# First full version: hand-synchronised causal attention with folded KV weights, a split-precision score path and a top-1 mixture of experts

A Trainium2 kernel in raw Bass, reviewed for correctness before it was run.

## The reference

~~~python
import numpy as np
import jax
import jax.numpy as jnp
def _softmax(x, axis=-1):
    return jax.nn.softmax(x, axis=axis)
def _gelu(x):
    return jax.nn.gelu(x, approximate=True)
def _silu(x):
    return jax.nn.silu(x)
def _sigmoid(x):
    return jax.nn.sigmoid(x)
def _layernorm(x, axis=-1, eps=1e-05):
    m = jnp.mean(x, axis=axis, keepdims=True)
    v = jnp.var(x, axis=axis, keepdims=True)
    return (x - m) / jnp.sqrt(v + eps)
def _scatter_add(tgt, idx, src, axis=0):
    return tgt.at[idx].add(src)
def _segment_sum(src, seg, n):
    return jax.ops.segment_sum(src, seg, n)
kernel_name = 'mk_prb_d1_jaxref_r8_12df89'
def setup_inputs(seed: int=0):
    np.random.seed(seed)
    _w = jnp.asarray
    def _L0_attn_setup():
        import jax, jax.numpy as jnp
        import numpy as np
        B, T, C = (64, 32, 128)
        N_HEAD, HEAD_SIZE, KV_RANK = (16, 64, 128)
        BLOCK_SIZE = 32
        key = jax.random.key(seed)
        ks = jax.random.split(key, 5)
        HD = N_HEAD * HEAD_SIZE
        def init(k, shape):
            fan_in = shape[0]
            bound = 1.0 / np.sqrt(fan_in)
            return jax.random.uniform(k, shape, jnp.float32, -bound, bound)
        return {'x': jax.random.normal(ks[0], (B, T, C), jnp.float32), 'w_kv_down': init(ks[1], (C, KV_RANK)), 'w_kv_up': init(ks[2], (KV_RANK, 2 * HD)), 'w_q': init(ks[3], (C, HD)), 'w_out': init(ks[4], (HD, C))}
    _L0_attn_in = _L0_attn_setup()
    def _L0_ffn_setup():
        import jax, jax.numpy as jnp
        import numpy as np
        B, T, D, E, H = (8, 256, 128, 8, 32)
        LN_EPS = 1e-05
        key = jax.random.key(seed)
        ks = jax.random.split(key, 4)
        return {'x': jax.random.normal(ks[0], (B, T, D), dtype=jnp.float32), 'Wg': jax.random.normal(ks[1], (E, D), dtype=jnp.float32) * 0.02, 'ln_scale': jnp.ones((E, D), dtype=jnp.float32), 'ln_bias': jnp.zeros((E, D), dtype=jnp.float32), 'W1': jax.random.normal(ks[2], (E, D, H), dtype=jnp.float32) * 0.02, 'b1': jnp.zeros((E, H), dtype=jnp.float32), 'W2': jax.random.normal(ks[3], (E, H, D), dtype=jnp.float32) * 0.02, 'b2': jnp.zeros((E, D), dtype=jnp.float32)}
    _L0_ffn_in = _L0_ffn_setup()
    _d = {'L0_attn_x': _L0_attn_in['x'], 'L0_attn_w_kv_down': _L0_attn_in['w_kv_down'], 'L0_attn_w_kv_up': _L0_attn_in['w_kv_up'], 'L0_attn_w_q': _L0_attn_in['w_q'], 'L0_attn_w_out': _L0_attn_in['w_out'], 'L0_ffn_Wg': _L0_ffn_in['Wg'], 'L0_ffn_ln_scale': _L0_ffn_in['ln_scale'], 'L0_ffn_ln_bias': _L0_ffn_in['ln_bias'], 'L0_ffn_W1': _L0_ffn_in['W1'], 'L0_ffn_b1': _L0_ffn_in['b1'], 'L0_ffn_W2': _L0_ffn_in['W2'], 'L0_ffn_b2': _L0_ffn_in['b2']}
    _x0 = _d['L0_attn_x']
    _d['L0_attn_x'] = jax.random.normal(jax.random.fold_in(jax.random.key(seed), 1), (4, 512, 128), dtype=_x0.dtype)
    del _x0
    return _d
def reference(L0_attn_x, L0_attn_w_kv_down, L0_attn_w_kv_up, L0_attn_w_q, L0_attn_w_out, L0_ffn_Wg, L0_ffn_ln_scale, L0_ffn_ln_bias, L0_ffn_W1, L0_ffn_b1, L0_ffn_W2, L0_ffn_b2):
    def _L0_attn_ref(x, w_kv_down, w_kv_up, w_q, w_out):
        import jax, jax.numpy as jnp
        import numpy as np
        B, T, C = (64, 32, 128)
        N_HEAD, HEAD_SIZE, KV_RANK = (16, 64, 128)
        BLOCK_SIZE = 32
        Bx, Tx, Cx = x.shape
        HD = N_HEAD * HEAD_SIZE
        latent_kv = x @ w_kv_down
        kv = latent_kv @ w_kv_up
        k, v = (kv[..., :HD], kv[..., HD:])
        k = k.reshape(Bx, Tx, N_HEAD, HEAD_SIZE)
        v = v.reshape(Bx, Tx, N_HEAD, HEAD_SIZE)
        q = (x @ w_q).reshape(Bx, Tx, N_HEAD, HEAD_SIZE)
        scale = HEAD_SIZE ** (-0.5)
        att = jnp.einsum('bqhd,bkhd->bhqk', q, k) * scale
        causal = jnp.tril(jnp.ones((Tx, Tx), dtype=bool))
        att = jnp.where(causal, att, -jnp.inf)
        att = jax.nn.softmax(att, axis=-1)
        y = jnp.einsum('bhqk,bkhd->bqhd', att, v)
        y = y.reshape(Bx, Tx, HD)
        return y @ w_out
    def _L0_ffn_ref(x, Wg, ln_scale, ln_bias, W1, b1, W2, b2):
        import jax, jax.numpy as jnp
        import numpy as np
        B, T, D, E, H = (8, 256, 128, 8, 32)
        LN_EPS = 1e-05
        Bs, Ts, Ds = x.shape
        xt = x.reshape(Bs * Ts, Ds)
        logits = xt @ Wg.T
        top1 = jnp.argmax(logits, axis=-1)
        mu = jnp.mean(xt, axis=-1, keepdims=True)
        var = jnp.mean(jnp.square(xt - mu), axis=-1, keepdims=True)
        xhat = (xt - mu) * jax.lax.rsqrt(var + LN_EPS)
        n_experts = Wg.shape[0]
        def body(y, p):
            s_e, b_e, w1, bb1, w2, bb2, eid = p
            h = jax.nn.gelu((xhat * s_e + b_e) @ w1 + bb1, approximate=False)
            out = h @ w2 + bb2
            mask = (top1 == eid)[:, None].astype(out.dtype)
            return (y + mask * out, None)
        y0 = jnp.zeros_like(xt)
        y, _ = jax.lax.scan(body, y0, (ln_scale, ln_bias, W1, b1, W2, b2, jnp.arange(n_experts)))
        return y.reshape(Bs, Ts, Ds)
    x = L0_attn_x
    xn = _layernorm(x, axis=-1)
    x = x + _L0_attn_ref(xn, L0_attn_w_kv_down, L0_attn_w_kv_up, L0_attn_w_q, L0_attn_w_out) + _L0_ffn_ref(xn, L0_ffn_Wg, L0_ffn_ln_scale, L0_ffn_ln_bias, L0_ffn_W1, L0_ffn_b1, L0_ffn_W2, L0_ffn_b2)
    return x
_drawn_inputs = setup_inputs
def setup_inputs(seed=0):
    import zlib
    import numpy as np
    out = dict(_drawn_inputs(seed))
    spreads = {'L0_ffn_ln_scale': (1.0, 0.6),
     'L0_ffn_ln_bias': (0.0, 0.8),
     'L0_ffn_b1': (0.0, 0.8),
     'L0_ffn_b2': (0.0, 0.1)}
    factors = {'L0_attn_w_q': 8.0, 'L0_ffn_W1': 4.001, 'L0_ffn_W2': 3.646}
    for name, (base, spread) in spreads.items():
        noise = np.random.default_rng([zlib.crc32(name.encode()), seed]).standard_normal(out[name].shape)
        drawn = base * np.exp(spread * noise) if base else spread * noise
        out[name] = jnp.asarray(drawn.astype(out[name].dtype))
    for name, factor in factors.items():
        out[name] = (out[name] * factor).astype(out[name].dtype)
    return out
~~~

## The kernel

A first version; none has passed the check yet.

The kernel computes layer norm, 16-head causal attention and a top-1 expert FFN in one raw program, with every dependency carried by explicit semaphores. The KV down and up projections are folded into one weight, and the Q/K/V projections and scores run as float32r high and low parts that keep near-fp32 accuracy. Heads go two at a time through a pipeline in which scores of unit u, maxima of u+1, projections up to u+2 and the value product of u-1 share eight PSUM banks. The row maximum is subtracted inside the score matmul through constant -1/64 rows, and setup data lives inside `yT` until attention overwrites it.

~~~python
import concourse.bass as bass
from concourse import mybir
from contextlib import ExitStack
F32 = mybir.dt.float32
F32R = mybir.dt.float32r
BF16 = mybir.dt.bfloat16
ALU = mybir.AluOpType
ACT = mybir.ActivationFunctionType
P = 128
NEG = -1.0e30
LN_EPS = 1e-5
def attention_and_experts(nc, x, w_kv_down, w_kv_up, w_q, w_out, wg, ln_scale, ln_bias, w1, b1, w2, b2, out):
    B, T, C = x.shape
    HD = w_q.shape[1]
    E, _, HID = w1.shape
    DH = 64
    PAIRS = HD // P
    TT = T // P
    NT = B * TT
    TOK = B * T
    G = E * HID // P
    EG = E // G
    UNITS = PAIRS * B
    SCALE = float(DH) ** -0.5
    assert C == P and T == 512 and w_kv_down.shape[1] == P and B == 4
    with ExitStack() as ctx:
        def sb(name, shape, dt=F32):
            return ctx.enter_context(nc.sbuf_tensor(name, shape, dt))
        def bank(name):
            return ctx.enter_context(nc.psum_tensor(name, [P, 512], F32))
        def sem(name):
            return ctx.enter_context(nc.semaphore(name))
        yT = sb("yT", [P, PAIRS, TOK])
        xn = yT[:, 7, :].rearrange("p (t c) -> p t c", c=C)
        xhat = yT[:, 6, :].rearrange("p (t c) -> p t c", c=C)
        xnT = yT[:, 5, :]
        xhatT = yT[:, 4, :]
        kv_up = yT[:, 3, :]
        wq_raw = yT[:, 2, 0:HD]
        w1_sb, w1s, w1b = (yT[:, 2, HD + n * E * HID:HD + (n + 1) * E * HID].rearrange("p (e h) -> p e h", e=E)
                           for n in range(3))
        x_sb = yT[:, 1, :].rearrange("p (t c) -> p t c", c=C)
        mask_new = yT[0:E, 0, :]
        wd, wdT = yT[:, 2, TOK - 2 * P:TOK - P], yT[:, 2, TOK - P:TOK]
        xh = sb("xh", [P, TOK], F32R)
        xl = sb("xl", [P, TOK], F32R)
        w_all = sb("w_all", [P, PAIRS, 6, P], F32R)
        w_qk = sb("w_qk", [P, 4, P], F32R)
        w_v = sb("w_v", [P, 2, P], F32R)
        gT = sb("gT", [P, G, TOK])
        mask_kept = nc.dram_tensor("mask_kept", [E, TOK], F32).ap()
        w2_sb = sb("w2_sb", [P, G, C])
        b2_sb = sb("b2_sb", [E, C])
        rows8 = sb("rows8", [E, 3, C])
        cols8 = sb("cols8", [P, 3, E])
        b1_rows = sb("b1_rows", [G, P])
        bias_h = sb("bias_h", [P, G])
        ident = sb("ident", [P, P])
        identb = sb("identb", [P, P], BF16)
        neg_kq = sb("neg_kq", [P, P], BF16)
        neg_qk = sb("neg_qk", [P, 512])
        ones = sb("ones", [P, DH])
        ones_r = sb("ones_r", [P, P], F32R)
        expand = sb("expand", [E, E * HID])
        order = sb("order", [P, E])
        stats = sb("stats", [P, NT, 6])
        mv = sb("mv", [P, NT, 2])
        nrm = sb("nrm", [P, 4, NT])
        logit = sb("logit", [P, NT, E])
        pick = sb("pick", [P, NT, E])
        best = sb("best", [P, 2, NT])
        QS = [[sb(f"QS{i}{h}", [P, 512], F32R) for h in range(2)] for i in range(2)]
        KD = [[sb(f"KD{i}{h}", [P, 512], F32R) for h in range(2)] for i in range(2)]
        KL = [[sb(f"KL{i}{h}", [P, 512], F32R) for h in range(2)] for i in range(2)]
        QM = [[sb(f"QM{i}{h}", [P, 512], F32R) for h in range(2)] for i in range(2)]
        PR = [[sb(f"PR{i}{h}", [P, 1280]) for h in range(2)] for i in range(2)]
        PS = [[sb(f"PS{i}{h}", [P, 384]) for h in range(2)] for i in range(2)]
        VS = [sb(f"VS{i}", [P, 512]) for i in range(4)]
        DG = [sb(f"DG{h}", [P, TT, P], F32R) for h in range(2)]
        mx = [sb(f"mx{h}", [P, TT]) for h in range(2)]
        scratch = sb("scratch", [P, 512])
        rden = sb("rden", [P, 512])
        wout_sb = PR[0][1][:, 0:PAIRS * C].rearrange("p (r c) -> p r c", c=C)
        x_again = [PR[0][0][:, 0:512], PR[0][0][:, 512:1024], VS[2][:], VS[0][:]]
        res = [VS[1], scratch]
        maskT = xl[0:E, :].bitcast(F32)
        st_a, st_b, st_c = bank("st_a"), bank("st_b"), bank("st_c")
        bd, be = bank("bd"), bank("be")
        bq, bk = bank("bq"), bank("bk")
        by = bank("by")
        d_x = [sem(f"d_x{b}") for b in range(B)]
        d_wd = sem("d_wd")
        d_kv = sem("d_kv")
        d_wq = sem("d_wq")
        d_small = sem("d_small")
        d_late = sem("d_late")
        d_mask = sem("d_mask")
        d_xa = [sem(f"d_xa{b}") for b in range(B)]
        d_wqk = sem("d_wqk")
        d_wv = sem("d_wv")
        d_out = [sem(f"d_out{i}") for i in range(2)]
        g_const = sem("g_const")
        g_step = sem("g_step")
        v_step = sem("v_step")
        p_wdT = sem("p_wdT")
        v_wdT = sem("v_wdT")
        p_fold = sem("p_fold")
        a_fold = sem("a_fold")
        v_fold = sem("v_fold")
        v_var = sem("v_var")
        a_std = sem("a_std")
        v_xn = sem("v_xn")
        p_xnT = sem("p_xnT")
        a_xnT = sem("a_xnT")
        v_xnT = sem("v_xnT")
        v_xhat = sem("v_xhat")
        p_xhatT = sem("p_xhatT")
        v_xhatT = sem("v_xhatT")
        p_rows = sem("p_rows")
        v_cols = sem("v_cols")
        p_bias = sem("p_bias")
        v_bias = sem("v_bias")
        p_logit = sem("p_logit")
        v_mask = sem("v_mask")
        p_hid = sem("p_hid")
        a_hid = sem("a_hid")
        p_maskT = sem("p_maskT")
        v_maskT = sem("v_maskT")
        p_exp = sem("p_exp")
        v_gm = sem("v_gm")
        s_q, s_k, s_v = sem("s_q"), sem("s_k"), sem("s_v")
        a_q, a_k, a_v = sem("a_q"), sem("a_k"), sem("a_v")
        v_q, v_k = sem("v_q"), sem("v_k")
        s_x, v_x = sem("s_x"), sem("v_x")
        v_turn = sem("v_turn")
        g_d, s_m, a_m = sem("g_d"), sem("s_m"), sem("a_m")
        s_st, a_e = sem("s_st"), sem("a_e")
        g_s1 = sem("g_s1")
        g_s = sem("g_s")
        s_y, s_l = sem("s_y"), sem("s_l")
        v_r, v_n = sem("v_r"), sem("v_n")
        s_o, v_o = sem("s_o"), sem("v_o")
        x_v = x.rearrange("b (j p) c -> p (b j) c", p=P)
        out_v = out.rearrange("b (j p) c -> p (b j) c", p=P)
        block = ctx.enter_context(nc.Block())
        tbank = [st_a, st_b, st_c, by]
        mbank = [bd, be, bq, bk]
        @block.sync
        def _(sp):
            sp.dma_start(wd, w_kv_down).then_inc(d_wd, 16)
            for b in range(B):
                sp.dma_start(x_sb[:, b * TT:(b + 1) * TT, :], x_v[:, b * TT:(b + 1) * TT, :]).then_inc(d_x[b], 16)
            sp.dma_start(kv_up, w_kv_up).then_inc(d_kv, 16)
            sp.dma_start(wq_raw, w_q).then_inc(d_wq, 16)
            sp.dma_start(rows8[:, 0, :], wg).then_inc(d_small, 16)
            sp.dma_start(rows8[:, 1, :], ln_scale).then_inc(d_small, 16)
            sp.dma_start(rows8[:, 2, :], ln_bias).then_inc(d_small, 16)
            sp.dma_start(b1_rows[:], b1.rearrange("(g e) h -> g (e h)", g=G)).then_inc(d_small, 16)
            sp.dma_start(w1_sb, w1.rearrange("e d h -> d e h")).then_inc(d_small, 16)
            sp.dma_start(w2_sb[:], w2.rearrange("(g e) h c -> (e h) g c", g=G)).then_inc(d_late, 16)
            sp.dma_start(b2_sb[:], b2).then_inc(d_late, 16)
            sp.wait_ge(v_maskT, B)
            sp.dma_start(mask_kept, mask_new).then_inc(d_mask, 16)
            sp.wait_ge(a_fold, 5)
            sp.wait_ge(v_fold, 5)
            sp.dma_start(w_qk[:].bitcast(F32), w_all[:, 0, 0:4, :].bitcast(F32)).then_inc(d_wqk, 16)
            sp.dma_start(w_v[:].bitcast(F32), w_all[:, 0, 4:6, :].bitcast(F32)).then_inc(d_wv, 16)
            sp.wait_ge(d_mask, 16)
            with sp.Fori(1, PAIRS) as p:
                sp.wait_ge(s_k, B * p)
                sp.dma_start(w_qk[:].bitcast(F32), w_all[:, p, 0:4, :].bitcast(F32)).then_inc(d_wqk, 16)
                sp.wait_ge(s_v, B * p)
                sp.dma_start(w_v[:].bitcast(F32), w_all[:, p, 4:6, :].bitcast(F32)).then_inc(d_wv, 16)
            sp.wait_ge(s_l, UNITS - 1)
            sp.dma_start(wout_sb, w_out.rearrange("(r p) c -> p r c", p=P)).then_inc(d_late, 16)
            sp.dma_start(maskT, mask_kept).then_inc(d_late, 16)
            for b in range(B):
                sp.dma_start(x_again[b].rearrange("p (t c) -> p t c", c=C), x_v[:, b * TT:(b + 1) * TT, :]).then_inc(d_xa[b], 16)
            for b in range(B):
                sp.wait_ge(v_o, b + 1)
                sp.dma_start(out_v[:, b * TT:(b + 1) * TT, :],
                             res[b % 2][:].rearrange("p (t c) -> p t c", c=C)).then_inc(d_out[b % 2], 16)
            for i in range(2):
                sp.wait_ge(d_out[i], 16 * B // 2)
        @block.gpsimd
        def _(pool):
            done = [0]
            def ordered(ins):
                done[0] += 1
                ins.then_inc(g_step, 1)
                pool.wait_ge(g_step, done[0])
            ordered(nc.gpsimd.memset(ident[:], 0.0))
            nc.gpsimd.affine_select(out=ident[:], in_=ident[:], compare_op=ALU.not_equal, fill=1.0, base=0,
                                    pattern=[[-1, P]], channel_multiplier=1).then_inc(g_const, 1)
            ordered(nc.gpsimd.memset(identb[:], 0.0))
            nc.gpsimd.affine_select(out=identb[:], in_=identb[:], compare_op=ALU.not_equal, fill=1.0, base=0,
                                    pattern=[[-1, P]], channel_multiplier=1).then_inc(g_const, 1)
            ordered(nc.gpsimd.memset(neg_kq[:], 0.0))
            nc.gpsimd.affine_select(out=neg_kq[:], in_=neg_kq[:], compare_op=ALU.is_ge, fill=NEG, base=0,
                                    pattern=[[1, P]], channel_multiplier=-1).then_inc(g_const, 1)
            ordered(nc.gpsimd.memset(neg_qk[:], 0.0))
            nc.gpsimd.affine_select(out=neg_qk[:, 384:512], in_=neg_qk[:, 384:512], compare_op=ALU.is_ge,
                                    fill=NEG, base=0, pattern=[[-1, P]], channel_multiplier=1).then_inc(g_const, 1)
            ordered(nc.gpsimd.memset(expand[:], 0.0))
            nc.gpsimd.affine_select(out=expand[:].rearrange("e (f h) -> e f h", f=E),
                                    in_=expand[:].rearrange("e (f h) -> e f h", f=E),
                                    compare_op=ALU.not_equal, fill=1.0, base=0,
                                    pattern=[[-1, E], [0, HID]], channel_multiplier=1).then_inc(g_const, 1)
            nc.gpsimd.memset(ones[:], 1.0)
            nc.gpsimd.memset(ones_r[:].bitcast(F32), 1.0)
            for e in range(E):
                last = nc.gpsimd.memset(order[:, e:e + 1], float(E - e))
            ordered(last)
            for i in range(2):
                ordered(nc.gpsimd.memset(KL[i][0][DH:P, :].bitcast(F32), -1.0 / DH))
                last = nc.gpsimd.memset(KL[i][1][0:DH, :].bitcast(F32), -1.0 / DH)
                if i == 0:
                    ordered(last)
            last.then_inc(g_const, 1)
            pool.wait_ge(g_const, 6)
            nsum = [0]
            def diagonal(u, h):
                pool.wait_ge(v_x, 3 * (2 * u + h + 1))
                nc.gpsimd.tensor_tensor(DG[h][:], ident[:].unsqueeze(1).to_broadcast([P, TT, P]),
                                        mx[h][:].unsqueeze(2).to_broadcast([P, TT, P]),
                                        ALU.mult).then_inc(g_d, 1)
            def sums(u, i, h):
                pr, ps = PR[i][h], PS[i][h]
                pool.wait_ge(a_e, 3 * (2 * u + h + 1))
                base = 2 * (2 * u + h)
                nc.gpsimd.tensor_tensor(ps[:, 0:384], pr[:, 128:512], pr[:, 512:896], ALU.add).then_inc(g_s1, 1)
                pool.wait_ge(g_s1, base + 1)
                nc.gpsimd.tensor_tensor(ps[:, 128:384], ps[:, 128:384], pr[:, 1024:1280], ALU.add).then_inc(g_s1, 1)
                pool.wait_ge(g_s1, base + 2)
                nc.gpsimd.tensor_tensor(ps[:, 256:384], ps[:, 256:384], pr[:, 896:1024], ALU.add).then_inc(g_s, 1)
            def step(u, i, first=False, last=False):
                if not first:
                    sums(u, i, 0)
                    sums(u, i, 1)
                if not last:
                    diagonal(u + 1, 0)
                    diagonal(u + 1, 1)
            step(-1, 1, first=True)
            for b in range(B):
                step(b, b % 2)
            with pool.Fori(1, PAIRS - 1) as p:
                for b in range(B):
                    step(B * p + b, b % 2)
            for b in range(B):
                step(B * (PAIRS - 1) + b, b % 2, last=b == B - 1)
        @block.scalar
        def _(act):
            for n in range(4):
                act.wait_ge(p_fold, n + 1)
                o = (2, 4)[n // 2]
                dst = w_all[:, 4 * (n % 2):4 * (n % 2) + 4, o, :]
                nc.scalar.activation(dst, mbank[n][:].rearrange("p (r c) -> p r c", c=P), ACT.Copy).then_inc(a_fold, 1)
            act.wait_ge(d_wq, 16)
            nc.scalar.activation(w_all[:, :, 0, :], wq_raw.rearrange("p (r c) -> p r c", c=P), ACT.Copy,
                                 scale=SCALE).then_inc(a_fold, 1)
            for k in range(2):
                act.wait_ge(v_var, k + 1)
                nc.scalar.activation(nrm[:, 1, :], nrm[:, 0, :], ACT.Sqrt).then_inc(a_std, 1)
                if k == 0:
                    for b in range(B):
                        act.wait_ge(p_xnT, b + 1)
                        nc.scalar.activation(xh[:, b * T:(b + 1) * T], tbank[b][:], ACT.Copy).then_inc(a_xnT, 1)
            act.wait_ge(v_bias, 1)
            for n in range(G * B):
                g, b = n // B, n % B
                act.wait_ge(p_hid, n + 1)
                nc.scalar.activation(gT[:, g, b * T:(b + 1) * T], mbank[n % 4][:], ACT.Gelu,
                                     bias=bias_h[:, g:g + 1]).then_inc(a_hid, 1)
            def high_parts(u, i):
                act.wait_ge(s_q, u + 1)
                nc.scalar.activation(QS[i][0][0:DH, :], bq[0:DH, :], ACT.Copy)
                nc.scalar.activation(QS[i][1][DH:P, :], bq[DH:P, :], ACT.Copy).then_inc(a_q, 1)
            def high_keys(u, i):
                act.wait_ge(s_k, u + 1)
                nc.scalar.activation(KD[i][0][0:DH, :], bk[0:DH, :], ACT.Copy)
                nc.scalar.activation(KD[i][0][DH:P, :], bk[0:DH, :], ACT.Copy)
                nc.scalar.activation(KD[i][1][0:DH, :], bk[DH:P, :], ACT.Copy)
                nc.scalar.activation(KD[i][1][DH:P, :], bk[DH:P, :], ACT.Copy).then_inc(a_k, 1)
            def values(u, s):
                act.wait_ge(s_v, u + 1)
                nc.scalar.activation(VS[s][:], by[:], ACT.Copy).then_inc(a_v, 1)
            def max_rows(u, i, h):
                act.wait_ge(s_m, 2 * u + h + 1)
                rows = slice(DH, P) if h == 0 else slice(0, DH)
                nc.scalar.activation(QM[i][h][rows, :], (be, bd)[h][rows, :], ACT.Copy).then_inc(a_m, 1)
            def exps(u, i, h):
                for n, (src, c0, w) in enumerate(((st_a, 0, 512), (st_b, 512, 512), (st_c, 1024, 256))):
                    act.wait_ge(s_st, 3 * (2 * u + h) + n + 1)
                    nc.scalar.activation(PR[i][h][:, c0:c0 + w], src[:, 0:w], ACT.Exp).then_inc(a_e, 1)
            def step(u, b, first=False, more=True, far=True):
                i = b % 2
                if not first:
                    exps(u, i, 0)
                if more:
                    values(u + 1, (b + 1) % 4)
                if not first:
                    exps(u, i, 1)
                if far:
                    high_parts(u + 2, i)
                if more:
                    max_rows(u + 1, 1 - i, 0)
                if far:
                    high_keys(u + 2, i)
                if more:
                    max_rows(u + 1, 1 - i, 1)
            high_parts(0, 0)
            high_keys(0, 0)
            step(-1, 3, first=True)
            for b in range(B):
                step(b, b)
            with act.Fori(1, PAIRS - 1) as p:
                for b in range(B):
                    step(B * p + b, b)
            for b in range(B):
                step(B * (PAIRS - 1) + b, b, more=b < B - 1, far=b < B - 2)
        @block.vector
        def _(dve):
            done = [0]
            def ordered(ins):
                done[0] += 1
                ins.then_inc(v_step, 1)
                dve.wait_ge(v_step, done[0])
            dve.wait_ge(g_const, 6)
            def layer_norm(k, src, dst, signal):
                for t in range(NT):
                    if k == 0 and t % TT == 0:
                        dve.wait_ge(d_x[t // TT], 16)
                    last = nc.vector.bn_stats(stats[:, t, :], src[:, t, :])
                ordered(last)
                for t in range(NT):
                    last = nc.vector.bn_aggr(mv[:, t, :], stats[:, t, :])
                ordered(last)
                var, r, t2 = nrm[:, 0, :], nrm[:, 2, :], nrm[:, 3, :]
                nc.vector.tensor_scalar(var, mv[:, :, 1], LN_EPS, None, ALU.add).then_inc(v_var, 1)
                dve.wait_ge(a_std, k + 1)
                ordered(nc.vector.reciprocal(r, nrm[:, 1, :]))
                ordered(nc.vector.tensor_tensor(t2, r, r, ALU.mult))
                ordered(nc.vector.tensor_tensor(t2, t2, var, ALU.mult))
                ordered(nc.vector.tensor_scalar(t2, t2, -0.5, 1.5, ALU.mult, ALU.add))
                ordered(nc.vector.tensor_tensor(r, r, t2, ALU.mult))
                for t in range(NT):
                    last = nc.vector.tensor_scalar(dst[:, t, :], src[:, t, :], mv[:, t, 0:1], nrm[:, 2, t:t + 1],
                                                   ALU.subtract, ALU.mult)
                    if t == NT - 1:
                        last.then_inc(signal, 1)
                dve.wait_ge(signal, 1)
            dve.wait_ge(p_wdT, 1)
            nc.vector.tensor_copy(wdT, by[:, 0:P]).then_inc(v_wdT, 1)
            layer_norm(0, x_sb, xn, v_xn)
            for n in range(4):
                dve.wait_ge(a_fold, n + 1)
                o = (2, 4)[n // 2]
                rs = slice(4 * (n % 2), 4 * (n % 2) + 4)
                nc.vector.tensor_tensor(w_all[:, rs, o + 1, :], mbank[n][:].rearrange("p (r c) -> p r c", c=P),
                                        w_all[:, rs, o, :].bitcast(F32), ALU.subtract).then_inc(v_fold, 1)
            dve.wait_ge(a_fold, 5)
            nc.vector.scalar_tensor_tensor(out=w_all[:, :, 1, :], in0=wq_raw.rearrange("p (r c) -> p r c", c=P),
                                           scalar=SCALE, in1=w_all[:, :, 0, :].bitcast(F32), op0=ALU.mult,
                                           op1=ALU.subtract).then_inc(v_fold, 1)
            for b in range(B):
                c = slice(b * T, (b + 1) * T)
                dve.wait_ge(a_xnT, b + 1)
                nc.vector.tensor_tensor(xl[:, c], tbank[b][:], xh[:, c].bitcast(F32), ALU.subtract)
                nc.vector.tensor_copy(xnT[:, c], tbank[b][:]).then_inc(v_xnT, 1)
            layer_norm(1, xn, xhat, v_xhat)
            dve.wait_ge(p_rows, 1)
            nc.vector.tensor_copy(cols8[:].rearrange("p a e -> p (a e)"), mbank[0][:, 0:3 * E]).then_inc(v_cols, 1)
            dve.wait_ge(v_cols, 1)
            dve.wait_ge(d_small, 16 * 5)
            nc.vector.tensor_tensor(w1s, w1_sb, cols8[:, 1, :].unsqueeze(2).to_broadcast([P, E, HID]), ALU.mult)
            nc.vector.tensor_tensor(w1b, w1_sb, cols8[:, 2, :].unsqueeze(2).to_broadcast([P, E, HID]),
                                    ALU.mult).then_inc(v_cols, 1)
            for b in range(B):
                dve.wait_ge(p_xhatT, b + 1)
                nc.vector.tensor_copy(xhatT[:, b * T:(b + 1) * T], tbank[b][:]).then_inc(v_xhatT, 1)
            dve.wait_ge(p_bias, 1)
            nc.vector.tensor_copy(bias_h[:], mbank[1][:, 0:G]).then_inc(v_bias, 1)
            dve.wait_ge(p_logit, 1)
            ordered(nc.vector.tensor_copy(logit[:].rearrange("p t e -> p (t e)"), mbank[2][:, 0:NT * E]))
            ordered(nc.vector.tensor_reduce(best[:, 0, :], logit[:], mybir.AxisListType.X, ALU.max))
            ordered(nc.vector.tensor_tensor(pick[:], logit[:], best[:, 0, :].unsqueeze(2).to_broadcast([P, NT, E]),
                                            ALU.is_ge))
            ordered(nc.vector.tensor_tensor(pick[:], pick[:], order[:].unsqueeze(1).to_broadcast([P, NT, E]),
                                            ALU.mult))
            ordered(nc.vector.tensor_reduce(best[:, 1, :], pick[:], mybir.AxisListType.X, ALU.max))
            nc.vector.tensor_tensor(pick[:], pick[:], best[:, 1, :].unsqueeze(2).to_broadcast([P, NT, E]),
                                    ALU.is_ge).then_inc(v_mask, 1)
            for b in range(B):
                dve.wait_ge(p_maskT, b + 1)
                nc.vector.tensor_copy(mask_new[:, b * T:(b + 1) * T], tbank[b][0:E, :]).then_inc(v_maskT, 1)
            for n in range(G * B):
                g, b = n // B, n % B
                dve.wait_ge(p_exp, n + 1)
                dve.wait_ge(a_hid, n + 1)
                c = gT[:, g, b * T:(b + 1) * T]
                nc.vector.tensor_tensor(c, tbank[n % 4][:], c, ALU.mult).then_inc(v_gm, 1)
            def low_parts(u, i):
                dve.wait_ge(a_q, u + 1)
                for h in range(2):
                    own = slice(0, DH) if h == 0 else slice(DH, P)
                    other = slice(DH, P) if h == 0 else slice(0, DH)
                    nc.vector.tensor_tensor(QS[i][h][other, :], bq[own, :], QS[i][h][own, :].bitcast(F32),
                                            ALU.subtract)
                    last = nc.vector.tensor_copy(QM[i][h][own, :], QS[i][h][own, :].bitcast(F32))
                last.then_inc(v_q, 1)
            def low_keys(u, i):
                dve.wait_ge(a_k, u + 1)
                for h in range(2):
                    own = slice(0, DH) if h == 0 else slice(DH, P)
                    last = nc.vector.tensor_tensor(KL[i][h][own, :], bk[own, :], KD[i][h][own, :].bitcast(F32),
                                                   ALU.subtract)
                last.then_inc(v_k, 1)
            def maxima(u, h):
                base = 3 * (2 * u + h)
                for n, parts in enumerate((((bd, 0, 3),), ((be, 0, 2), (be, 384, 0)), ((bd, 0, 1),))):
                    dve.wait_ge(s_x, base + n + 1)
                    dve.sem_inc(v_turn, 1)
                    for src, c0, j in parts:
                        w = P * (j + 1)
                        last = nc.vector.tensor_tensor_reduce(
                            out=src[:, c0:c0 + w], in0=src[:, c0:c0 + w], in1=neg_qk[:, 512 - w:512], scale=1.0,
                            scalar=-3.0e38, op0=ALU.add, op1=ALU.max, accum_out=mx[h][:, j:j + 1])
                    last.then_inc(v_x, 1)
            dve.wait_ge(d_mask, 16)
            def normalise(u, p, b):
                dve.wait_ge(s_l, u + 1)
                nc.vector.reciprocal(rden[:], bk[:]).then_inc(v_r, 1)
                dve.wait_ge(v_r, u + 1)
                dve.wait_ge(s_y, u + 1)
                nc.vector.tensor_tensor(yT[:, p, b * T:(b + 1) * T], by[:], rden[:], ALU.mult).then_inc(v_n, 1)
            def step(u, p, b, first=False, norm=True, more=True, far=True):
                i = b % 2
                if more:
                    maxima(u + 1, 0)
                    maxima(u + 1, 1)
                if norm:
                    normalise(u - 1, p if b else p - 1, (b - 1) % B)
                if far:
                    low_parts(u + 2, i)
                    low_keys(u + 2, i)
            low_parts(0, 0)
            low_keys(0, 0)
            step(-1, 0, 3, norm=False)
            for b in range(B):
                step(b, 0, b, norm=b > 0)
            with dve.Fori(1, PAIRS - 1) as p:
                for b in range(B):
                    step(B * p + b, p, b)
            for b in range(B):
                step(B * (PAIRS - 1) + b, PAIRS - 1, b, more=b < B - 1, far=b < B - 2)
            normalise(UNITS - 1, PAIRS - 1, B - 1)
            for b in range(B):
                dve.wait_ge(s_o, b + 1)
                if b >= 2:
                    dve.wait_ge(d_out[b % 2], 16)
                dve.wait_ge(d_xa[b], 16)
                nc.vector.tensor_tensor(res[b % 2][:], tbank[b][:], x_again[b], ALU.add).then_inc(v_o, 1)
        @block.tensor
        def _(pe):
            mm = nc.tensor.matmul
            pe.wait_ge(g_const, 6)
            pe.wait_ge(d_wd, 16)
            nc.tensor.transpose(by[:, 0:P], wd, ident[:]).then_inc(p_wdT, 1)
            pe.wait_ge(v_wdT, 1)
            pe.wait_ge(d_kv, 16)
            for n in range(4):
                mm(mbank[n][:], wdT, kv_up[:, n * 512:(n + 1) * 512], start=True, stop=True).then_inc(p_fold, 1)
            pe.wait_ge(v_xn, 1)
            for b in range(B):
                for j in range(TT):
                    last = nc.tensor.transpose(tbank[b][:, j * P:(j + 1) * P], xn[:, b * TT + j, :], ident[:])
                last.then_inc(p_xnT, 1)
            pe.wait_ge(v_fold, 4)
            pe.wait_ge(d_small, 16 * 5)
            for a in range(3):
                last = nc.tensor.transpose(mbank[0][:, a * E:(a + 1) * E], rows8[:, a, :], ident[0:E, 0:E])
            last.then_inc(p_rows, 1)
            pe.wait_ge(v_cols, 1)
            pe.wait_ge(v_xnT, B)
            for t in range(NT):
                last = mm(mbank[2][:, t * E:(t + 1) * E], xnT[:, t * P:(t + 1) * P], cols8[:, 0, :], start=True, stop=True)
            last.then_inc(p_logit, 1)
            pe.wait_ge(v_xhat, 1)
            for b in range(B):
                for j in range(TT):
                    last = nc.tensor.transpose(tbank[b][:, j * P:(j + 1) * P], xhat[:, b * TT + j, :], ident[:])
                last.then_inc(p_xhatT, 1)
            pe.wait_ge(v_cols, 2)
            for g in range(G):
                mm(mbank[1][:, g:g + 1], w1b.rearrange("p e h -> p (e h)")[:, g * P:(g + 1) * P],
                   ones[:, 0:1], start=True, stop=False)
                last = mm(mbank[1][:, g:g + 1], b1_rows[:], ident[0:G, g:g + 1], start=False, stop=True)
            last.then_inc(p_bias, 1)
            pe.wait_ge(v_bias, 1)
            pe.wait_ge(v_mask, 1)
            for n in range(G * B):
                g, b = n // B, n % B
                if g == 0:
                    pe.wait_ge(v_xhatT, b + 1)
                if n >= 4:
                    pe.wait_ge(a_hid, n - 3)
                mm(mbank[n % 4][:], w1s.rearrange("p e h -> p (e h)")[:, g * P:(g + 1) * P],
                   xhatT[:, b * T:(b + 1) * T], start=True, stop=True).then_inc(p_hid, 1)
            for b in range(B):
                for j in range(TT):
                    last = nc.tensor.transpose(tbank[b][0:E, j * P:(j + 1) * P], pick[:, b * TT + j, :], ident[:])
                last.then_inc(p_maskT, 1)
            for n in range(G * B):
                g, b = n // B, n % B
                if n < B:
                    pe.wait_ge(v_maskT, B)
                else:
                    pe.wait_ge(v_gm, n - 3)
                mm(tbank[n % 4][:], expand[:, g * P:(g + 1) * P], mask_new[:, b * T:(b + 1) * T],
                   start=True, stop=True).then_inc(p_exp, 1)
            pe.wait_ge(v_gm, G * B)
            pe.wait_ge(a_hid, G * B)
            def project_q(p, b):
                c = slice(b * T, (b + 1) * T)
                for n, (w, xx) in enumerate(((0, xh), (0, xl), (1, xh))):
                    last = mm(bq[:], w_qk[:, w, :], xx[:, c], start=n == 0, stop=n == 2)
                last.then_inc(s_q, 1)
            def project_k(p, b):
                c = slice(b * T, (b + 1) * T)
                for n, (w, xx) in enumerate(((2, xh), (2, xl), (3, xh))):
                    last = mm(bk[:], w_qk[:, w, :], xx[:, c], start=n == 0, stop=n == 2)
                last.then_inc(s_k, 1)
            def project_v(b):
                for j in range(TT):
                    c = slice(b * T + j * P, b * T + (j + 1) * P)
                    for n, (xx, w) in enumerate(((xh, 0), (xh, 1), (xl, 0))):
                        last = mm(by[:, j * P:(j + 1) * P], xx[:, c], w_v[:, w, :], start=n == 0, stop=n == 2)
                last.then_inc(s_v, 1)
            def score_piece(i, h, dst, parts):
                for c0, j in parts:
                    w = T - P * j
                    k = slice(j * P, (j + 1) * P)
                    mm(dst[:, c0:c0 + w], KD[i][h][:, k], QS[i][h][:, T - w:T], start=True, stop=False)
                    mm(dst[:, c0:c0 + w], KL[i][h][:, k], QM[i][h][:, T - w:T], start=False, stop=False)
                    last = mm(dst[:, c0:c0 + P], identb[:], neg_kq[:], start=False, stop=True)
                last.then_inc(s_st, 1)
            def all_scores(u, i, h):
                pe.wait_ge(a_m, 2 * u + h + 1)
                for n, (dst, parts) in enumerate(((st_a, ((0, 0),)), (st_b, ((0, 1), (384, 3))), (st_c, ((0, 2),)))):
                    s = 3 * (2 * u + h) + n - 2
                    if not isinstance(s, int) or s > 0:
                        pe.wait_ge(a_e, s)
                    score_piece(i, h, dst, parts)
            def max_piece(i, h, dst, parts):
                for c0, j in parts:
                    w = P * (j + 1)
                    last = mm(dst[:, c0:c0 + w], QS[i][h][:, j * P:(j + 1) * P], KD[i][h][:, 0:w], start=True, stop=True)
                last.then_inc(s_x, 1)
            def pv(b, j):
                i, s = b % 2, b % 4
                w = T - P * j
                c0 = (0, 512, 1024, 896)[j]
                for h in range(2):
                    last = mm(by[h * DH:(h + 1) * DH, P * j:T], VS[s][:, j * P + h * DH:j * P + (h + 1) * DH],
                              PR[i][h][:, c0:c0 + w], start=j == 0, stop=j == TT - 1)
                if j == TT - 1:
                    last.then_inc(s_y, 1)
            def denominators(b):
                i = b % 2
                for h in range(2):
                    mm(bk[h * DH:(h + 1) * DH, 0:P], ones[:], PR[i][h][:, 0:P], start=True, stop=True)
                    last = mm(bk[h * DH:(h + 1) * DH, P:T], ones[:], PS[i][h][:], start=True, stop=True)
                last.then_inc(s_l, 1)
            def spread_max(h):
                mm((be, bd)[h][:], ones_r[:], DG[h][:].rearrange("p t c -> p (t c)"), start=True, stop=True).then_inc(s_m, 1)
            def step(u, p, b, first=False, prev=True, more=True, far=True):
                i = b % 2
                nb, fb, pb = (b + 1) % B, (b + 2) % B, (b - 1) % B
                np_ = p if b < B - 1 else p + 1
                fp = p if b < B - 2 else p + 1
                if not first:
                    all_scores(u, i, 0)
                if more:
                    pe.wait_ge(d_wv, 16 * (np_ + 1))
                    if not first and (prev and not (isinstance(u, int) and u < 2)):
                        pe.wait_ge(v_n, u - 1)
                    project_v(nb)
                if not first:
                    all_scores(u, i, 1)
                if more:
                    pe.wait_ge(v_q, u + 2)
                    pe.wait_ge(v_k, u + 2)
                    if not first:
                        pe.wait_ge(a_m, 2 * u + 2)
                    max_piece(1 - i, 0, bd, ((0, 3),))
                    max_piece(1 - i, 0, be, ((0, 2), (384, 0)))
                if prev:
                    if more:
                        pe.wait_ge(a_v, u + 2)
                    else:
                        pe.wait_ge(v_n, u - 1)
                        pe.wait_ge(v_r, u - 1)
                    pe.wait_ge(a_e, 6 * u)
                    pv(pb, 0)
                if more:
                    pe.wait_ge(v_x, 6 * (u + 1) + 1)
                    max_piece(1 - i, 0, bd, ((0, 1),))
                if prev:
                    pv(pb, 1)
                if more:
                    pe.wait_ge(v_x, 6 * (u + 1) + 3)
                    max_piece(1 - i, 1, bd, ((0, 3),))
                    max_piece(1 - i, 1, be, ((0, 2), (384, 0)))
                if prev:
                    pv(pb, 2)
                    pv(pb, 3)
                if more:
                    pe.wait_ge(v_x, 6 * (u + 1) + 4)
                    max_piece(1 - i, 1, bd, ((0, 1),))
                if prev:
                    pe.wait_ge(g_s, 2 * u)
                    denominators(pb)
                if far:
                    pe.wait_ge(d_wqk, 16 * (fp + 1))
                    pe.wait_ge(v_q, u + 2)
                    project_q(fp, fb)
                if more:
                    pe.wait_ge(g_d, 2 * (u + 1) + 1)
                    pe.wait_ge(v_x, 6 * (u + 1) + 5)
                    spread_max(0)
                if far:
                    if prev:
                        pe.wait_ge(v_r, u)
                    project_k(fp, fb)
                if more:
                    pe.wait_ge(g_d, 2 * (u + 1) + 2)
                    pe.wait_ge(v_x, 6 * (u + 1) + 6)
                    spread_max(1)
            pe.wait_ge(d_wqk, 16)
            project_q(0, 0)
            project_k(0, 0)
            step(-1, -1, B - 1, first=True, prev=False)
            for b in range(B):
                step(b, 0, b, prev=b > 0)
            with pe.Fori(1, PAIRS - 1) as p:
                for b in range(B):
                    step(B * p + b, p, b)
            for b in range(B):
                step(B * (PAIRS - 1) + b, PAIRS - 1, b, more=b < B - 1, far=b < B - 2)
            pe.wait_ge(a_e, 6 * UNITS)
            pe.wait_ge(v_n, UNITS - 1)
            for j in range(TT):
                pv(B - 1, j)
            pe.wait_ge(g_s, 2 * UNITS)
            pe.wait_ge(v_r, UNITS - 1)
            denominators(B - 1)
            pe.wait_ge(d_late, 16 * 4)
            pe.wait_ge(v_n, UNITS)
            for b in range(B):
                for j in range(TT):
                    c = slice(b * T + j * P, b * T + (j + 1) * P)
                    dst = tbank[b][:, j * P:(j + 1) * P]
                    mm(dst, maskT[:, c], b2_sb[:], start=True, stop=False)
                    for g in range(G):
                        mm(dst, gT[:, g, c], w2_sb[:, g, :], start=False, stop=False)
                    for r in range(PAIRS):
                        last = mm(dst, yT[:, r, c], wout_sb[:, r, :], start=False, stop=r == PAIRS - 1)
                last.then_inc(s_o, 1)
_INS = ["L0_attn_x", "L0_attn_w_kv_down", "L0_attn_w_kv_up", "L0_attn_w_q", "L0_attn_w_out", "L0_ffn_Wg",
        "L0_ffn_ln_scale", "L0_ffn_ln_bias", "L0_ffn_W1", "L0_ffn_b1", "L0_ffn_W2", "L0_ffn_b2"]
def kernel(**inputs):
    import numpy as _np
    import concourse.bacc as _bacc
    from concourse import mybir as _mybir
    from concourse.bass_utils import run_bass_kernel_spmd as _run
    nc = _bacc.Bacc("TRN2", target_bir_lowering=False, num_devices=1)
    arrays, args = {}, []
    for name in _INS:
        a = _np.ascontiguousarray(inputs[name])
        arrays[f"in_{name}_dram"] = a
        args.append(nc.dram_tensor(f"in_{name}_dram", a.shape, _mybir.dt.from_np(a.dtype), kind="ExternalInput").ap())
    shape = inputs["L0_attn_x"].shape
    dt = _mybir.dt.from_np(_np.dtype("float32"))
    args.append(nc.dram_tensor("out_0_dram", shape, dt, kind="ExternalOutput").ap())
    attention_and_experts(nc, *args)
    r = _run(nc, [arrays], core_ids=[0])
    return r.results[0]["out_0_dram"]
~~~

## The check

The check is the build for the chip, then a run in the instruction-level simulator with its race detector on. The run must end, and the outputs must be finite and agree with the reference within bounds. The ways it can end:

A. it passes
B. a data race: two accesses to the same memory (SBUF, PSUM or DRAM) that nothing orders, a PSUM bank conflict among them
C. a semaphore race: a wait that different increments can meet, or an increment or clear that is not ordered with a wait and can change what the wait sees
D. deadlock or hang: instructions wait on each other for ever, whether the build finds the cycle, the simulator stops, or the run times out
E. NaN or inf turns up in an output or on the way
F. wrong values: finite, but they differ from the reference by more than the check allows
G. a read of memory that was never written or still holds another tile's data, or an access out of bounds
H. the build refuses the kernel: no space, an operand or instruction that the hardware rules do not allow, or a check of the builder such as low-precision accumulation
I. the chip stops the program with an error

## The review, before the run

**Space.** Summing the `sb` tensors gives about 212,300 bytes per partition: `yT` 65,536, `w_all` 24,576, the QS/KD/KL/QM set 32,768, `PR` 20,480. The SBUF page of the Trainium skill leaves about 208 KiB (212,992) after the descriptor scratch. It fits with a few hundred bytes spare. The eight `bank` calls take all of PSUM.

**Setup order.** The DVE's first layer norm needs `a_std`, which ACT gives after four `p_fold` waits and `d_wq`. PE's folds need only `v_wdT` and `d_kv`, so there is no cycle. Bank reuse is covered by `v_wdT`, `v_fold` 4, `v_xhat`, `v_bias`, `v_mask`, `a_hid`, `v_maskT` and `v_gm`. Same-engine read-after-write goes through `ordered` or a wait on the DVE's own signal.

**Banks in the main loop, step u:**
- `bd`, `be`: each rewrite waits for the matching `v_x` (6(u+1)+1, +3, +4, +5, +6). `pe.wait_ge(a_m, 2 * u + 2)` covers ACT's reads of the spread maxima.
- `bq`: `project_q` for u+2 waits `v_q` u+2, and the DVE read itself follows `a_q`.
- `bk`: the denominators of u-1 follow `v_k` u+2, and `project_k` follows `v_r` u. With no more work, step 31 uses `v_r` 30 and the tail uses 31.
- `by`: `project_v` waits `v_n` u-1. That wait is skipped for u=0 and u=1, when no `pv` result is in the bank. There `all_scores` has already waited on `a_m`, which ACT raises after `values(u)`.
- `st_a/b/c`: piece k waits `a_e` ≥ k-2, exactly the previous tenant's read.

**SBUF double buffers.** QS, KD, KL and QM slot i is rewritten for u+2 only after `s_q`/`s_k` u+3, which follow `all_scores(u)` on PE. `PR` and `PS` of u-2 are free once PE reaches unit u, because `denominators` waits `g_s` first. `DG` and `mx` are closed through `g_d` and the next `s_x`.

**Weight DMAs.** `w_qk` for pair p waits `s_k` 4p and is needed in step 4p-2. K of unit 4p-1 finishes in step 4p-3. `w_v` waits `s_v` 4p, reached in step 4p-2 and needed in 4p-1. No cycle, and only one transfer per semaphore is outstanding in the loop.

**Counts.** Totals are `a_e` and `v_x` 192, `g_s` 64, `g_s1` 128, `d_late` 64 and `d_small` 80. `d_late` and `d_small` are each waited at their full sum. `v_turn` is never waited on.

**Aliases at the end.** `s_l` ≥ 31 means unit 30 is finished, so `PR[0]`, `VS[0]`, `VS[2]` and `xl` are dead when `wout_sb`, `x_again` and `maskT` land. `res` uses `VS[1]` and `scratch`, guarded by `d_out`. `mask_new` is saved before pair 0 is written (`dve.wait_ge(d_mask, 16)`).

**PSUM flags.** `pv` keeps two groups open in `by`, on partitions 0–63 and 64–127. The PSUM page of the Trainium skill makes zero regions bank × quadrant, so neither start clears the other. The mask matmul that carries the stop writes only 128 columns of its group, and stop has no effect on the data.

**Numerics.** Scores are kh·(qh+ql) + kl·qh minus a maximum that is identical for every key, so rounding the maximum cancels. Masked entries give exp(-1e30)=0. The piece offsets 0/512/1024/896 agree among `exps`, `sums` and `pv`. Ties go to the first expert through `order`. All read columns of `PR`, `mx`, `bk` and `by` are written.

**Least trust.** The float32r operands not produced by a float32r write deserve least trust: `w_qk` and `w_v` filled by DMA through `.bitcast(F32)`, and `ones_r` and the `KL` rows by fp32 memset. A producer check in the build would refuse them. The values are already rounded or exact, so the arithmetic is sound. The thin SBUF margin comes second.

Chances: A 52, B 8, C 3, D 4, E 3, F 5, G 2, H 21, I 2.

Forecast: A

## The result

The version passed the check.

## Why

The pass shows that the build accepted the kernel, the run ended, no race was reported, and the outputs were within bounds. The reasons below come from counting in the code. No version with a part left out was run, so the effect of each slip named here is not run.

**`by` holds both projected values and the value product.** In step u, `pe.wait_ge(v_n, u - 1)` stands before `project_v`, so `normalise(u-2)` has read the bank. `pe.wait_ge(a_v, u + 2)` stands before `pv`, so ACT has copied V of unit u+1. The first wait is skipped for u = 0 and 1, when the bank holds only V of unit u. `all_scores(u, i, 0)` has already waited for `a_m` 2u+1, which ACT raises after `values(u)`. Extending the skip to u = 2 would drop the wait that protects the product of unit 0.

**`bk` holds keys and denominators.** `pe.wait_ge(v_k, u + 2)` precedes `denominators`, and `pe.wait_ge(v_r, u)` precedes `project_k`. Step 31 has no key wait, but the last `project_k` is in step 29 and step 30 waited for its readers. It needs only `v_r` 30, which it takes. A wait one lower before `project_k` would let keys overwrite denominators still being read.

**`st_a`, `st_b`, `st_c`.** The piece numbered k = 3(2u+h)+n waits for `a_e` ≥ k-2. The previous tenant, piece k-3, raises `a_e` to exactly that value.

**`bd` and `be`.** The 2u+2 in `pe.wait_ge(a_m, 2 * u + 2)` covers ACT's reads of both spread maxima of unit u. Inside a step, the `v_x` waits at +1, +3, +4, +5 and +6 cover the DVE's last read of each bank before its reuse.

**Slots.** `exps(u)` overwrites the `PR` slot of u-2 only after scores of u. On PE these follow `denominators` of u-2, which waited for `g_s` 2(u-1). The `PS` slot of u-2 is freed by the same matmuls.

**Weight transfers.** `w_qk` for pair p waits for `s_k` 4p, raised in step 4p-3 and needed in step 4p-2. `w_v` waits for `s_v` 4p, raised in step 4p-2 and needed in 4p-1. Each load overwrites finished weights and closes no cycle. At most one transfer per semaphore is in flight there.

**Aliases.** In `yT[:, 2, :]`, `wq_raw` takes 1024 columns, the three w1 views 768, and `wd` with `wdT` 256, which is exactly 2048. `mask_new` leaves through `mask_kept`, and `dve.wait_ge(d_mask, 16)` stands before attention's first write to `yT`. At the end, `sp.wait_ge(s_l, UNITS - 1)` means PE has finished with unit 30. That frees `PR[0]`, `VS[0]`, `VS[2]` and `xl`, while unit 31 uses `PR[1]` and `VS[3]`.

**Constants.** `g_const` receives one increment from each of five `affine_select` calls and one from the last `KL` memset, which makes the 6 that is waited for. The memset of `KL[i][0][DH:P, :]` covers other partitions than the final one and goes through `ordered` as well.

**Numerics.** The rows of -1/64 in `KL` against 64 rows of the maximum in `QM` subtract the same number from every key of a query. Rounding that maximum to float32r therefore cancels in the quotient. The DVE's Newton step after `ACT.Sqrt` corrects the table's error in the norm.

The pass settles that the float32r operands filled by DMA or memset through `.bitcast(F32)` are accepted. It does not show whether the build has a producer rule that these lines satisfy or none that concerns them. It also gives no size for the output error.

## On a chip

The pass does not show the accuracy of the chip's own `Exp`, `Gelu` and `Sqrt` tables or of its float32r rounding; the Trainium skill's ScalarE page calls the tables approximate and advises measuring. It also leaves open the real overlap of ACT, DVE and PE on PSUM: by the code every bank changes hands through a semaphore raised by the reading or writing instruction or by a later one on the same engine (`a_m` for `by` at u = 0 and 1), but no chip run is shown.

## The review in hindsight

The forecast was right. The deciding step was to take each bank by tenant and set the wait's number against the increment of the previous reader, including the peeled steps where a wait is skipped. The line on `by` is the best example: it found the `a_m` wait that covers ACT's copy of V at u = 0 and 1, where no `v_n` wait is taken.

The 21 given to H rested mainly on a producer check for float32r operands that nothing shown states, so it was a reasonable doubt with no line to close it.

One sentence leaves a step out: it says that `QM` slot i is rewritten "only after `s_q`/`s_k` u+3" and does not name the wait for the rows with the maximum. `max_rows` rewrites those after `s_m`, which PE raises in step u+1, after `s_q`/`s_k` u+3 and `all_scores(u)`, so the sentence holds. The constants were not counted either: the six `g_const` increments, and the `ordered` calls around the `KL` memsets, went unmentioned.

## What to carry to other kernels

In a hand-synchronised pipeline, list the tenants of each PSUM bank in PE order and compare every reuse wait with the exact count the previous reader leaves behind. Do the peeled first and last steps separately, because waits are dropped there; for each one check that its hazard is absent or that another wait on the same path already covers it. Where setup data or final loads share memory with loop buffers, check column ranges to the last element and name the finished unit that frees each slot.
